# A change to a kernel

A Trainium2 kernel in raw Bass. Each change is traced through the code before it is run; then its result is given, and at the end why.

## The inputs

From the reference program:

~~~python
kernel_name = 'mk_macaron_d1_jaxref_r8_068b1b'
_drawn_inputs = setup_inputs
def setup_inputs(seed: int=0):
    np.random.seed(seed)
    _w = jnp.asarray
    def _L0_attn_setup():
        import jax, jax.numpy as jnp
        import numpy as np
        HEADS = 16
        PHI = (1.0 + np.sqrt(5.0)) / 2.0
        def phi_bias(L):
            pos = jnp.arange(L, dtype=jnp.float32) * PHI % 1.0
            dist = jnp.abs(pos[:, None] - pos[None, :])
            return jnp.log(jnp.exp(-dist) + 1e-08)
        key = jax.random.key(seed)
        k1, k2, k3, k4 = jax.random.split(key, 4)
        B, L, D = (2, 256, 128)
        x = jax.random.normal(k1, (B, L, D), dtype=jnp.float32)
        w_qkv = jax.random.normal(k2, (D, 3 * D), dtype=jnp.float32) * D ** (-0.5)
        w_proj = jax.random.normal(k3, (D, D), dtype=jnp.float32) * D ** (-0.5)
        b_proj = jax.random.normal(k4, (D,), dtype=jnp.float32) * 0.01
        return {'x': x, 'w_qkv': w_qkv, 'w_proj': w_proj, 'b_proj': b_proj}
    _L0_attn_in = _L0_attn_setup()
    def _L0_ffn_setup():
        import jax, jax.numpy as jnp
        import numpy as np
        DIM = 128
        HIDDEN = 512
        E = 8
        B, S = (2, 512)
        key = jax.random.key(seed)
        ks = jax.random.split(key, 8)
        sd = 1.0 / np.sqrt(DIM)
        sh = 1.0 / np.sqrt(HIDDEN)
        return {'x': jax.random.normal(ks[0], (B, S, DIM), dtype=jnp.float32), 'router_w': jax.random.uniform(ks[1], (DIM, E), jnp.float32, -sd, sd), 'router_b': jax.random.uniform(ks[2], (E,), jnp.float32, -sd, sd), 'w1': jax.random.uniform(ks[3], (E, DIM, 2 * HIDDEN), jnp.float32, -sd, sd), 'b1': jax.random.uniform(ks[4], (E, 2 * HIDDEN), jnp.float32, -sd, sd), 'w2': jax.random.uniform(ks[5], (E, HIDDEN, DIM), jnp.float32, -sh, sh), 'b2': jax.random.uniform(ks[6], (E, DIM), jnp.float32, -sh, sh)}
    _L0_ffn_in = _L0_ffn_setup()
    _d = {'L0_attn_x': _L0_attn_in['x'], 'L0_attn_w_qkv': _L0_attn_in['w_qkv'], 'L0_attn_w_proj': _L0_attn_in['w_proj'], 'L0_attn_b_proj': _L0_attn_in['b_proj'], 'L0_ffn_router_w': _L0_ffn_in['router_w'], 'L0_ffn_router_b': _L0_ffn_in['router_b'], 'L0_ffn_w1': _L0_ffn_in['w1'], 'L0_ffn_b1': _L0_ffn_in['b1'], 'L0_ffn_w2': _L0_ffn_in['w2'], 'L0_ffn_b2': _L0_ffn_in['b2']}
    _x0 = _d['L0_attn_x']
    _d['L0_attn_x'] = jax.random.normal(jax.random.fold_in(jax.random.key(seed), 1), (4, 1024, 128), dtype=_x0.dtype)
    del _x0
    return _d
def setup_inputs(seed=0):
    import zlib
    import numpy as np
    out = dict(_drawn_inputs(seed))
    spreads = {}
    factors = {'L0_attn_b_proj': 3.85, 'L0_ffn_b1': 3.219}
    for name, (base, spread) in spreads.items():
        noise = np.random.default_rng([zlib.crc32(name.encode()), seed]).standard_normal(out[name].shape)
        drawn = base * np.exp(spread * noise) if base else spread * noise
        out[name] = jnp.asarray(drawn.astype(out[name].dtype))
    for name, factor in factors.items():
        out[name] = (out[name] * factor).astype(out[name].dtype)
    return out
~~~

## The kernel

This version passes the check below. Parts that the changes do not touch are left out, as marked.

~~~python
from contextlib import ExitStack
import concourse.bass as bass
from concourse import mybir
P = 128
D = 128
B, L = 4, 1024
NTOK = B * L
NT = NTOK // P
HEADS, DH = 16, 8
NHEAD = B * HEADS
E, HID = 8, 512
ET = NT + E - 1
MAGIC = float(3 << 29)
MAGIC2 = float(3 << 30)
MIDDLE = NTOK // 2
CT = 8
CHUNKS = NT // CT
OFFS = 2 * P
KCOLS = NTOK // OFFS
EMPTY = P
ROW = 2 * D
W1 = 2 * HID + 2 * HID // P
KT = L // P
HALF = 512
QUART = 256
VW = DH + 1
COMBO = 9 * DH
BIAS0, BIASN = COMBO, 6 * KT
MAX0 = BIAS0 + BIASN
TROWS = MAX0 + 2
SLOTS = 5
PARTS = "mhl", "hml"
STORES = 4
SROWS = 4 * DH
DIMSTEP = HEADS * 2 * L
SLOTSTEP = DH * DIMSTEP
BATCHSTEP = SLOTS * SLOTSTEP
PBLK = L
AHEAD = 5
LEAD = 2
RUNUP = 10
EARLY = 4
XBUF = 4
NBUF = 4
LN_EPS = 1e-5
ALU = mybir.AluOpType
ACT = mybir.ActivationFunctionType
AX = mybir.AxisListType
F32 = mybir.dt.float32
# ... lines 50 to 63 stand in the diff
    def sb(self, name, shape, dt=F32):
        return self.ctx.enter_context(self.nc.sbuf_tensor(name, shape, dt))
    def ps(self, name, shape, dt=F32):
        return self.ctx.enter_context(self.nc.psum_tensor(name, shape, dt))
    def sem(self, name):
        return self.ctx.enter_context(self.nc.semaphore(name))
def store_rows(eng, d, g, n):
    to = d.stored[g.turn][0:NTOK].rearrange("(p t) r -> p t r", p=P)
    eng.dma_start(to[:, 4 * n:4 * n + 4, :], g.xn[:, 4 * n:4 * n + 4, :]).then_inc(g.s_put, 16)
def load_first_layer(sp, d, g, e):
    sp.dma_start(g.w1[:, e * W1:(e + 1) * W1], d.w1[:, e * W1:(e + 1) * W1]).then_inc(g.s_w, 16)
def load_second_layer(sp, d, g, e):
    sp.dma_start(g.w2[:, e * HID:(e + 1) * HID], d.w2[:, e * HID:(e + 1) * HID]).then_inc(g.s_w, 16)
def store_empty(eng, d, g):
    eng.dma_start(d.stored[g.turn][NTOK:, :], d.padding).then_inc(g.s_put, 16)
def load_rows(pool, d, g, i):
    pool.indirect_dma_start(
        out=g.xs[:, i % XBUF, :], out_offset=None, in_=d.stored[g.turn],
        in_offset=bass.IndirectOffsetOnAxis(ap=g.idx[:, i:i + 1], axis=0)).then_inc(g.s_xs[i % XBUF], 16)
def load_first_rows(pool, d, g):
    pool.wait_ge(g.s_put, 16 * (NT // 4 + 1))
    pool.wait_ge(g.s_idx, 1)
    for i in range(XBUF - 1):
        load_rows(pool, d, g, i)
class Plan:
    def __init__(self, m, tag, counts):
        self.near, self.pad, self.start, self.mine = (m.sb(f"{n}_{tag}", [P, E + 1]) for n in
                                                      ("near", "pad", "start", "mine"))
        self.at = m.sb(f"at_{tag}", [P, 1])
        self.before, self.eidf = m.sb(f"before_{tag}", [P, ET, E]), m.sb(f"eidf_{tag}", [P, ET])
        self.slot = m.sb(f"slot_{tag}", [P, 2, ET], F16)
        self.above, self.none = m.sb(f"above_{tag}", [P, ET]), m.sb(f"none_{tag}", [P, ET])
        self.s_cnt, self.s_slot, self.s_ids = (m.sem(f"s_{n}_{tag}") for n in ("cnt", "slot", "ids"))
        self.counts = counts
class Router:
    def __init__(self, nc, m, tag, g, psL, table):
        def sb(name, shape, dt=F32):
# ... lines 101 to 108 stand in the diff
        self.named = sb("named", [P, 2, KCOLS, CT], F16)
        self.hot_off = sb("hot_off", [P, 2, CT // 2, OFFS, 2], F16)
        self.hot_col = sb("hot_col", [P, 2, KCOLS, E, CT], F16)
        self.copy = sb("table", [P, OFFS], F16)
        self.table = table
        self.s_hot, self.s_in, self.s_copy = (m.sem(f"s_{n}_{tag}") for n in ("hots", "table", "tcopy"))
        self.iota = g.const[:, C_IOTA:C_IOTA + E].unsqueeze(1).to_broadcast([P, CT, E])
    def logits(self, c):
        s = c % 2
        return self.v.tensor_tensor(self.logit_[:, s],
                                    self.psL[c % len(self.psL)][:, 0:CT * E].rearrange("p (j e) -> p j e", e=E),
                                    self.g.br[:].unsqueeze(1).to_broadcast([P, CT, E]), ALU.add)
    def best(self, c):
        return self.v.tensor_reduce(self.best_[:, c % 2], self.logit_[:, c % 2], AX.X, ALU.max)
    def equal(self, c):
        s = c % 2
        return self.v.tensor_tensor(self.eq_[:, s], self.logit_[:, s],
                                    self.best_[:, s].unsqueeze(2).to_broadcast([P, CT, E]), ALU.is_equal)
    def number(self, c):
        return self.v.tensor_tensor(self.eq_[:, c % 2], self.eq_[:, c % 2], self.iota, ALU.mult)
    def pick(self, c):
# ... lines 130 to 154 stand in the diff
    def near(self, c):
        return self.v.tensor_scalar(self.near_[:, c % 2], self.rank_[:, c % 2], -float(OFFS - 1) / 2, MAGIC2,
                                    ALU.add, ALU.add)
    def split(self, c):
        s = c % 2
        self.v.tensor_scalar(self.col_[:, s], self.near_[:, s], -MAGIC2, None, ALU.add)
        return self.v.scalar_tensor_tensor(out=self.off_[:, s], in0=self.near_[:, s], scalar=-MAGIC2,
                                           in1=self.rank_[:, s], op0=ALU.add, op1=ALU.subtract)
    def one_column(self, c):
        s = c % 2
        return self.v.tensor_tensor(self.onek[:, s],
                                    self.g.marks[:, M_COL:M_COL + KCOLS * CT].rearrange("p (k j) -> p k j", j=CT),
                                    self.col_[:, s].unsqueeze(1).to_broadcast([P, KCOLS, CT]), ALU.is_equal)
    def name(self, c):
        s = c % 2
        value = self.g.marks[:, M_VAL + c * CT:M_VAL + (c + 1) * CT]
        return self.v.tensor_tensor(self.named[:, s], self.onek[:, s],
                                    value.unsqueeze(1).to_broadcast([P, KCOLS, CT]), ALU.mult)
    def mark_rows(self, c, lo=0, hi=CT):
        s = c % 2
        pairs = [P, (hi - lo) // 2, OFFS, 2]
        return self.v.tensor_tensor(self.hot_off[:, s, lo // 2:hi // 2],
                                    self.g.marks[:, M_OFF:M_OFF + OFFS * 2].rearrange("p (o b) -> p o b", b=2)
                                    .unsqueeze(1).to_broadcast(pairs),
                                    self.off_[:, s, lo:hi].rearrange("p (a b) -> p a b", b=2).unsqueeze(2)
                                    .to_broadcast(pairs), ALU.is_equal)
    def mark_columns(self, c, lo=0, hi=CT):
        s = c % 2
# ... lines 183 to 189 stand in the diff
        dve.drain()
        dve.wait_ge(p.s_cnt, 1)
        self.near(c)
        self.v.tensor_scalar(p.near[:, 0:E], p.counts[:, 0:E], float(P - 1) / 2, MAGIC, ALU.add, ALU.add)
        self.v.memset(p.pad[:, 0:1], 0.0)
        dve.drain()
        self.split(c)
        self.v.tensor_scalar(p.pad[:, 1:E + 1], p.near[:, 0:E], -MAGIC, None, ALU.add)
        dve.drain()
        dve.wait_ge(self.s_in, c - 1)
        self.one_column(c)
        self.v.tensor_tensor_scan(p.start[:], self.g.const[:, C_ONE:C_ONE + E + 1], p.pad[:], 0.0, ALU.mult, ALU.add)
        self.mark_rows(c, 0, h)
        dve.drain()
        self.name(c)
        self.v.tensor_tensor(p.mine[:, 0:E], p.start[:, 0:E], self.g.const[:, C_MASK:C_MASK + E], ALU.mult)
        self.mark_rows(c, h, CT)
        dve.drain()
        self.v.tensor_reduce(p.at[:], p.mine[:, 0:E], AX.X, ALU.add)
        self.mark_columns(c, 0, h).then_inc(self.s_hot, 1)
        self.mark_columns(c, h, CT).then_inc(self.s_hot, 1)
        dve.drain()
def use_group(nc, pe, r, xT, n):
    s, at = n // 2 % len(r.psL), n % 2 * 4 * E
    for j in range(4):
        last = nc.tensor.matmul(r.psL[s][:, at + j * E:at + (j + 1) * E], xT[:, n % 2, j * D:(j + 1) * D],
                                r.g.wr[:], start=True, stop=True)
    return last
# ... lines 218 to 229 stand in the diff
    pe.wait_ge(r.s_hot, c + 1)
    for j in range(CT):
        if c == CHUNKS - 1 and j == CT // 2:
            pe.wait_ge(r.s_hot, c + 2)
        last = nc.tensor.matmul(r.table, r.hot_col[:, c % 2, :, :, j].rearrange("p k e -> p (k e)"),
                                r.hot_off[:, c % 2, j // 2, :, j % 2], start=(c == 0 and j == 0),
                                stop=(c == CHUNKS - 1 and j == CT - 1), skip_group_check=True)
    last.then_inc(r.s_in, 1)
def copy_table(nc, act, r):
    act.wait_ge(r.s_in, CHUNKS)
    nc.scalar.copy(r.copy[:], r.table).then_inc(r.s_copy, 1)
def pick_tokens(nc, pe, p, r, ids):
    pe.wait_ge(r.s_copy, 1)
    pe.wait_ge(p.s_slot, 1)
    for h in range(2):
        last = nc.tensor.matmul(ids, r.copy[:, h * P:(h + 1) * P], p.slot[:, h, :], start=(h == 0), stop=(h == 1))
    last.then_inc(p.s_ids, 1)
def plan_tiles(nc, dve, g, p, ids):
    nc.vector.tensor_scalar(p.slot[:], g.const[:, C_SLOT:C_SLOT + 2 * ET].rearrange("p (h i) -> p h i", i=ET),
                            p.at[:], None, ALU.is_equal).then_inc(p.s_slot, 1)
    nc.vector.tensor_tensor(p.before[:], p.start[:, 1:E + 1].unsqueeze(1).to_broadcast([P, ET, E]),
                            g.const[:, C_TILE:C_TILE + ET].unsqueeze(2).to_broadcast([P, ET, E]), ALU.is_le)
    dve.drain()
    nc.vector.tensor_reduce(p.eidf[:], p.before[:], AX.X, ALU.add)
    dve.drain()
    nc.vector.tensor_scalar(g.eid[:], p.eidf[0:1, :], float(E - 1), None, ALU.min)
    dve.wait_ge(p.s_ids, 1)
    nc.vector.tensor_scalar(p.above[:], ids, 0.0, -1.0, ALU.is_gt, ALU.mult)
    nc.vector.tensor_scalar(p.none[:], ids, 0.0, g.const[:, C_DUMP:C_DUMP + 1], ALU.is_equal, ALU.mult)
    dve.drain()
    nc.vector.scalar_tensor_tensor(out=p.above[:], in0=ids, scalar=float(MIDDLE), in1=p.above[:],
                                   op0=ALU.add, op1=ALU.add)
    dve.drain()
    nc.vector.tensor_tensor(g.idx[:], p.above[:], p.none[:], ALU.add).then_inc(g.s_idx, 1)
    dve.drain()
def ready_first_tile(nc, dve, g):
    dve.wait_ge(g.s_w, 16 * (2 * E))
    e = dve.value_load(g.eid[0:1, 0:1], min_val=0, max_val=E - 1)
    nc.vector.tensor_copy(g.w1s[:, 0, :], g.w1[:, bass.ds(e * W1, W1)])
def halve_bias(nc, act, g):
    act.wait_ge(g.s_b2, 16)
    nc.scalar.mul(g.b2, g.b2, 0.5)
def run_up(nc, pe, g, r):
    for _ in range(RUNUP):
        nc.tensor.matmul(r.table, g.const[:, C_ONE:C_ONE + P], g.const[:, 0:OFFS], start=True, stop=True)
def phase_first(nc, d, g):
    groups = NT // 4
    with ExitStack() as ctx:
        m = Mem(nc, ctx)
        def sem(name):
            return m.sem(f"s_{name}_first")
        def sb(name, shape, dt=F32):
            return m.sb(f"{name}_first", shape, dt)
        def banks(name, count):
            return [m.ps(f"{name}{s}_first", [P, HALF]) for s in range(count)]
        stats, mv = sb("stats", [P, CHUNKS, CT, 6]), sb("mv", [P, CHUNKS, CT, 2])
        var, std, rstd, less = (sb(n, [P, CHUNKS, CT]) for n in ("var", "std", "rstd", "less"))
        xT = sb("xT", [P, 2, HALF])
        psT, psL = banks("psT", 2), banks("psL", CHUNKS)
# ... lines 289 to 291 left out
        s_upto, s_rank, s_small, s_marks, s_again, s_fill = (
            sem(n) for n in ("upto", "rank", "small", "marks", "again", "fill"))
# ... lines 294 to 296 left out
        router = Router(nc, m, "first", g, psL, psI[:, 0:OFFS])
# ... lines 298 to 301 left out
        def live(c):
            return 0 <= c < CHUNKS
# ... lines 304 to 313 left out
        def _(sp):
            load_early(sp, 0, 1)
            load_early(sp, 1, 1)
            sp.dma_start(g.const[:, 0:C_DIAG], d.const[:, 0:C_DIAG]).then_inc(s_small, 16)
# ... lines 318 to 320 left out
            sp.dma_start(g.marks[:], d.marks).then_inc(s_marks, 16)
# ... lines 322 to 340 left out
        def _(dve):
            def statistics(c, lo=0, hi=CT):
                for j in range(lo, hi):
                    nc.vector.bn_stats(stats[:, c, j, :], x_of(CT * c + j))
            def aggregate(c, lo=0, hi=CT):
                for j in range(lo, hi):
                    nc.vector.bn_aggr(mv[:, c, j, :], stats[:, c, j, :])
            def variance(c, lo=0, hi=CT):
                nc.vector.tensor_scalar(var[:, c, lo:hi], mv[:, c, lo:hi, 1], LN_EPS, None, ALU.add)\
                    .then_inc(s_var, 1)
            def inverse(c, count, lo=0, hi=CT):
                dve.wait_ge(s_std, count)
                nc.vector.reciprocal(rstd[:, c, lo:hi], std[:, c, lo:hi])
                dve.drain()
                nc.vector.scalar_tensor_tensor(out=less[:, c, lo:hi], in0=mv[:, c, lo:hi, 0], scalar=-1.0,
                                               in1=rstd[:, c, lo:hi], op0=ALU.mult, op1=ALU.mult).then_inc(s_rs, 1)
            def normalise_first():
                for j in range(4):
                    last = nc.vector.tensor_scalar(xn[:, j, 0:D], x_of(j), mv[:, 0, j, 0:1], rstd[:, 0, j:j + 1],
                                                   ALU.subtract, ALU.mult)
# ... lines 361 to 375 left out
            for c in (1, 2):
                dve.wait_ge(s_src[2 * c], 16)
                statistics(c)
                dve.drain()
                aggregate(c)
                dve.drain()
                variance(c)
                if c == 1:
                    inverse(1, 3)
            dve.wait_ge(s_small, 3 * 16)
            for t in range(0, CHUNKS + 1):
                choose, place = live(t), live(t - 1)
                if choose:
                    dve.wait_ge(s_used, 2 * t + 2)
                    router.logits(t)
                if place:
                    dve.wait_ge(s_rank, t)
                    router.row(t - 1)
                dve.drain()
                if t == CHUNKS:
                    router.place_last(dve, t - 1, plan)
                    break
                if choose:
                    router.best(t)
                if place:
                    router.rank(t - 1)
                if t == 0:
                    inverse(2, 4)
                dve.drain()
                if choose:
                    router.equal(t)
                if place:
                    router.near(t - 1)
                if t == 0:
                    dve.wait_ge(s_src[6], 16)
                    statistics(3)
                dve.drain()
                if choose:
                    router.number(t)
                if place:
                    router.split(t - 1)
                if t == 0:
                    aggregate(3)
                dve.drain()
                if choose:
                    router.pick(t)
                if place:
                    if t == 1:
                        dve.wait_ge(s_marks, 16)
                    router.one_column(t - 1)
                if t == 0:
                    variance(3)
# ... lines 428 to 435 stand in the diff
                if choose:
                    router.scan(t).then_inc(s_upto, 1)
                if t == 1:
                    inverse(3, 5)
                if place:
                    if t >= 3:
                        dve.wait_ge(router.s_in, t - 2)
                    router.mark_rows(t - 1)
                    router.mark_columns(t - 1).then_inc(router.s_hot, 1)
                dve.drain()
            plan_tiles(nc, dve, g, plan, ids)
            ready_first_tile(nc, dve, g)
        @block.tensor
        def _(pe):
            def unread(count, bank):
                for _ in range(count):
                    nc.tensor.matmul(bank[:, 0:OFFS], fill[:, 0:P], fill[:], start=True, stop=True)
            pe.wait_ge(s_fill, 1)
            unread(10, plan.counts)
            pe.wait_ge(s_small, 3 * 16)
            def turn(n):
                if n == 0:
                    pe.wait_ge(s_xn, 1)
                else:
                    pe.wait_ge(s_xa, n)
                if n >= 2:
                    pe.wait_ge(s_xT, n - 1)
                for j in range(4):
                    last = nc.tensor.transpose(psT[n % 2][:, j * D:(j + 1) * D], xn[:, 4 * n + j, 0:D], g.ident)
                last.then_inc(s_tp, 1)
                unread(1, plan.counts)
            def use(n):
                pe.wait_ge(s_xT, n + 1)
                use_group(nc, pe, router, xT, n).then_inc(s_used, 1)
                if n < groups - 1:
                    unread(1, plan.counts)
            def logits(c):
                for n in (2 * c, 2 * c + 1):
                    turn(n)
# ... lines 475 to 480 stand in the diff
            logits(1)
            rank(0)
            logits(2)
            rank(1)
            logits(3)
            rank(2)
            enter_chunk(nc, pe, router, 0)
            enter_chunk(nc, pe, router, 1)
            unread(2, psT[1])
            rank(3)
            count_tokens(nc, pe, router, plan)
            unread(1, psT[1])
            enter_chunk(nc, pe, router, 2)
            unread(4, psT[1])
            enter_chunk(nc, pe, router, 3)
            unread(1, psT[1])
            pick_tokens(nc, pe, plan, router, ids)
            run_up(nc, pe, g, router)
        @block.scalar
        def _(act):
            act.dma_start(g.wr[:], d.router_w).then_inc(s_small, 16)
            act.dma_start(g.br[:], d.router_b.partition_broadcast(P)).then_inc(s_small, 16)
            def normalise(n):
                s = n // 2
                for j in range(4):
                    k = n % 2 * 4 + j
                    last = nc.scalar.activation(xn[:, 4 * n + j, 0:D], x_of(4 * n + j), ACT.Identity,
                                                bias=less[:, s, k:k + 1], scale=rstd[:, s, k:k + 1])
                last.then_inc(s_xa, 1)
            def turned(n):
                act.wait_ge(s_tp, n + 1)
                if n >= 2:
                    act.wait_ge(s_used, n - 1)
                nc.scalar.copy(xT[:, n % 2, :], psT[n % 2][:]).then_inc(s_xT, 1)
            def root_of(c, count, lo=0, hi=CT):
                act.wait_ge(s_var, count)
                nc.scalar.activation(std[:, c, lo:hi], var[:, c, lo:hi], ACT.Sqrt).then_inc(s_std, 1)
            root_of(0, 1, 0, 4)
            root_of(0, 2, 4, 8)
            act.wait_ge(s_rs, 2)
            normalise(1)
            turned(0)
            turned(1)
            root_of(1, 3)
            for c in range(1, CHUNKS):
                act.wait_ge(s_rs, c + 2)
                for n in (2 * c, 2 * c + 1):
                    normalise(n)
                if c + 1 < CHUNKS:
                    root_of(c + 1, c + 3)
                for n in (2 * c, 2 * c + 1):
                    turned(n)
            halve_bias(nc, act, g)
            copy_table(nc, act, router)
            nc.scalar.activation(warm[:], g.const[0:1, 0:1], ACT.Sigmoid)
def phase_attend(nc, d, g):
    groups = NT // 4
    with ExitStack() as ctx:
# ... lines 539 to 544 left out
        g.part = part = g.big[:, 2 * KT * PBLK - groups * 2 * 3 * HALF // 2:].bitcast(BF16)\
# ... lines 546 to 554 left out
        s_hi, s_less1, s_mid, s_less2, s_lo = (
            m.sem(f"s_{n}_attend") for n in ("hi", "less1", "mid", "less2", "lo"))
# ... lines 557 to 565 left out
        def piece(n, z, name):
            return part[:, n, z, PARTS[z].index(name), :]
# ... lines 568 to 587 left out
        def _(pool):
            for n in range(groups):
                pool.wait_ge(s_xn, n + 1)
                rows = x[:, 4 * n:4 * n + 4, :]
                nc.gpsimd.tensor_tensor(rows, rows, g.bproj[:].unsqueeze(1).to_broadcast([P, 4, D]), ALU.add)
        @block.vector
        def _(dve):
            nc.vector.tensor_scalar(minus[:], g.ident, -1.0, None, ALU.mult).then_inc(s_prep, 1)
            nc.vector.tensor_scalar(g.wqkv[:, 0:D], g.wqkv[:, 0:D], float(DH) ** -0.5, None, ALU.mult)\
# ... lines 597 to 601 left out
            for t in range(-2, groups):
                n, s = t + 1, (t + 1) % 2
                if live(n):
                    if n >= 2:
                        dve.wait_ge(s_tp, n - 1)
                    for j in range(4):
                        last = nc.vector.tensor_scalar(
                            xn[:, s, j * D:(j + 1) * D], x[:, 4 * n + j, :],
                            mv[:, s, j, 0:1], rstd[:, s, j:j + 1], ALU.subtract, ALU.mult)
# ... lines 611 to 729 left out
def phase_experts(nc, d, g, tag):
    to = d.results[tag]
    with ExitStack() as ctx:
# ... lines 733 to 757 left out
        def _(sp):
            if tag == "a":
                sp.dma_start(g.const[:, C_DIAG:], d.const[:, C_DIAG:]).then_inc(g.s_later, 16)
# ... lines 761 to 818 left out
        def _(dve):
            def expert(i):
                return dve.value_load(g.eid[0:1, bass.ds(i, 1)], min_val=0, max_val=E - 1)
            def step(i, r, at, q):
# ... lines 823 to 834 left out
                if live(at, 1):
# ... lines 836 to 840 left out
                    last = nc.vector.scalar_tensor_tensor(
                        out=y[:, 1 - s, :], in0=psY[1 - s][:, 0:D], scalar=0.5, in1=more,
                        op0=ALU.mult, op1=ALU.add)
                    last.then_inc(S["y"], 1)
                if live(at, 0):
                    if later(at, 0, 2):
                        dve.wait_ge(S["yp"], i - 1)
                    for c in range(4):
# ... lines 849 to 851 left out
                        last = nc.vector.scalar_tensor_tensor(
                            out=hid[:, s, c * P:(c + 1) * P], in0=psA[s][:, c * P:(c + 1) * P],
                            scalar=w1s[:, s, 2 * HID + c:2 * HID + c + 1],
                            in1=sig[:, s, c * P:(c + 1) * P], op0=ALU.add, op1=ALU.mult)
# ... lines 856 to 886 left out
    lo = (HEADS - 2 + side) * KT
# ... lines 888 to 894 left out
def load_num(sp, d, g, b, lo=0, hi=HEADS):
    sums = d.sums.rearrange("(b h) e t -> b h e t", h=HEADS)
    sp.dma_start(g.num[lo * DH:hi * DH, b % 2, :], sums[b, lo:hi, 0:DH, :]).then_inc(g.s_num_in[b], 16)
# ... lines 898 to 905 left out
def store_parts(eng, d, g, n, z):
    for slot, parts in (((0, "mhl"), (3, "h")), ((0, "hml"), (3, "hm")))[z]:
        first = g.part[:, n, z, PARTS[z].index(parts), :]
# ... lines 909 to 926 left out
def phase_attention_last(nc, d, g):
    with ExitStack() as ctx:
# ... lines 929 to 949 left out
        groups = NT // 4
# ... lines 951 to 956 left out
        pickhead = g.const[:, C_DIAG:C_DIAG + KT * P]
# ... lines 958 to 965 left out
        s_used, s_upto, s_rank, s_read = (m.sem(f"s_{n}_last") for n in ("used", "upto", "rank", "read"))
        router = Router(nc, m, "last", g, psL, psV[:, 0:OFFS])
        plan = Plan(m, "last", psL[CHUNKS % 2])
# ... lines 969 to 975 left out
        def steps(eng, step, lo, hi):
# ... lines 977 to 981 left out
            for i in range(N - NBUF, hi):
# ... lines 983 to 1078 left out
        def _(pe):
# ... lines 1080 to 1199 left out
            def unread(count):
                for _ in range(count):
                    nc.tensor.matmul(psD[0][:, 0:OFFS], g.const[:, C_ONE:C_ONE + P], g.const[:, 0:OFFS],
# ... lines 1203 to 1241 left out
        def _(dve):
# ... lines 1243 to 1272 left out
            def divide_last(n):
# ... lines 1274 to 1279 left out
                nc.vector.tensor_tensor(aT[:, n % 2, :], g.num[:, (B - 1) % 2, n % 2 * HALF:(n % 2 + 1) * HALF],
                                        psD[n % 2][:], ALU.mult).then_inc(s_aT_last, 1)
# ... lines 1282 to 1294 left out
            def inverse(c):
# ... lines 1296 to 1299 left out
                nc.vector.scalar_tensor_tensor(out=less[:, s, :], in0=mv[:, s, :, 0], scalar=-1.0,
                                               in1=rstd[:, s, :], op0=ALU.mult, op1=ALU.mult).then_inc(s_rs, 1)
            def normalise(n):
                s = n // 2 % 2
                for j in range(4):
                    k = n % 2 * 4 + j
                    last = nc.vector.tensor_scalar(
                        xn[:, 4 * n + j, 0:D], xt[:, 4 * n + j, :],
                        mv[:, s, k, 0:1], rstd[:, s, k:k + 1], ALU.subtract, ALU.mult)
                last.then_inc(s_xn, 1)
            def inverse_root(s):
                nc.vector.tensor_scalar(bits[:], var[:, s, :].bitcast(I32), 1, None, ALU.logical_shift_right)
                nc.vector.tensor_scalar(half_var[:], var[:, s, :], -0.5, None, ALU.mult)
                dve.drain()
                nc.vector.tensor_scalar(rstd[:, s, :].bitcast(I32), bits[:], -1.0, float(0x5f3759df),
                                        ALU.mult, ALU.add)
                for _ in range(3):
                    dve.drain()
                    nc.vector.tensor_tensor(root[:], rstd[:, s, :], rstd[:, s, :], ALU.mult)
                    dve.drain()
                    nc.vector.tensor_tensor(root[:], root[:], half_var[:], ALU.mult)
                    dve.drain()
                    nc.vector.scalar_tensor_tensor(out=rstd[:, s, :], in0=root[:], scalar=1.5,
                                                   in1=rstd[:, s, :], op0=ALU.add, op1=ALU.mult)
                dve.drain()
            def prepare_early(c):
                for n in (2 * c, 2 * c + 1):
                    new_x(n)
                    dve.drain()
                    statistics(n)
                dve.drain()
                aggregate(c)
                dve.drain()
                variance(c)
                dve.drain()
                inverse_root(c % 2)
                for n in (2 * c, 2 * c + 1):
                    normalise(n)
            def route(choose=None, place=None, fresh=None):
                if choose is not None:
                    dve.wait_ge(s_used, 2 * choose + 2)
                    router.logits(choose)
                if place is not None:
                    dve.wait_ge(s_rank, place + 1)
                    router.row(place).then_inc(s_read, 1)
                if fresh is not None:
                    new_x(2 * fresh)
                dve.drain()
                if place == CHUNKS - 1:
                    router.place_last(dve, place, plan)
                    return
                if choose is not None:
                    router.best(choose)
                if place is not None:
                    router.rank(place)
                if fresh is not None:
                    statistics(2 * fresh)
                dve.drain()
                if choose is not None:
                    router.equal(choose)
                if place is not None:
                    router.near(place)
                if fresh is not None:
                    new_x(2 * fresh + 1)
                dve.drain()
                if choose is not None:
                    router.number(choose)
                if place is not None:
                    router.split(place)
                if fresh is not None:
                    statistics(2 * fresh + 1)
                dve.drain()
                if choose is not None:
                    router.pick(choose)
                if place is not None:
                    router.one_column(place)
                if fresh is not None:
                    aggregate(fresh)
# ... lines 1378 to 1385 stand in the diff
                    variance(fresh).then_inc(s_var, 1)
                dve.drain()
                if choose is not None:
                    router.scan(choose).then_inc(s_upto, 1)
                if place is not None:
                    if place >= 2:
                        dve.wait_ge(router.s_in, place - 1)
                    router.mark_rows(place)
                    router.mark_columns(place).then_inc(router.s_hot, 1)
                dve.drain()
            steps(dve, step, -2, N - 1)
            prepare_early(0)
            prepare_early(1)
            route(choose=0)
            new_x(4)
            dve.drain()
            statistics(4)
            new_x(5)
            reciprocals(B - 1)
            dve.drain()
            statistics(5)
            dve.drain()
            aggregate(2)
            dve.drain()
            variance(2).then_inc(s_var, 1)
            divide_last(6)
            divide_last(7)
            inverse(2)
            route(choose=1, place=0, fresh=3)
            inverse(3)
            normalise(6)
            route(choose=2, place=1)
            route(choose=3, place=2)
            route(place=3)
            plan_tiles(nc, dve, g, plan, ids)
            ready_first_tile(nc, dve, g)
        @block.scalar
        def _(act):
            def step(i, r, at, q):
                for n in range(16):
                    if live(at, 0):
                        act.wait_ge(s_t, 16 * i + n + 1)
                        if n == 0 and later(at, 0, 2):
                            act.wait_ge(s_pv, i - 1)
                        if n == 0 and at in (0, 1):
                            for b in (2 * at, 2 * at + 1):
                                act.wait_ge(g.s_out[b], 32 * STORES)
                        kt, half = n // 2, n % 2
                        lo = kt * PBLK + half * HALF
                        nc.scalar.activation(prob[r % 2][:, lo:lo + HALF], psE[BANK[16 * (r % NBUF) + n]][:],
                                             ACT.Exp).then_inc(s_exp, 1)
                    if n == 0 and r % 2 == 1 and live(at, -2):
# ... lines 1438 to 1450 left out
            def between(at, p):
# ... lines 1452 to 1455 left out
                if (at, p) == (N, 3):
                    nc.scalar.activation(warm[:], g.const[0:1, 0:1], ACT.Sqrt)
# ... lines 1458 to 1471 left out
            nc.scalar.activation(warm[:], g.const[0:1, 0:1], ACT.Exp)
# ... lines 1473 to 1486 left out
            nc.scalar.activation(warm[:], g.const[0:1, 0:1], ACT.Sigmoid)
        @block.gpsimd
        def _(pool):
# ... lines 1490 to 1492 left out
            diag = g.const[:, C_DIAG:C_DIAG + KT * P].rearrange("p (k q) -> p k q", q=P)
            def step(i, r, at, q):
# ... lines 1495 to 1504 left out
                if live(at, 0):
                    if not live(at, 1):
                        pool.wait_ge(s_pv, i - 1)
                    nc.gpsimd.tensor_copy(
                        vst[r % 2][:, :, 0:DH].unsqueeze(1),
                        g.v[:, bass.ds(i, 1), :, :]).then_inc(s_vst, 1)
                    for h in range(2):
                        pool.wait_ge(s_exp, 16 * i + 8 * (h + 1))
                        dst = diag_blocks(prob[r % 2], h)
                        nc.gpsimd.tensor_tensor(dst, dst, diag[:, 4 * h:4 * h + 4, :],
                                                ALU.mult).then_inc(s_diag, 1)
# ... lines 1516 to 1533 left out
            def divide(n):
# ... lines 1535 to 1540 left out
                nc.gpsimd.tensor_tensor(aT[:, n % 2, :], g.num[:, b % 2, c], g.each[:, b % 2, c], ALU.mult)\
# ... lines 1542 to 1548 left out
def build(nc, ins, out):
    d, g = Names(), Names()
    d.x, d.w_qkv, d.w_proj, d.b_proj, d.router_w, d.router_b = ins[0:6]
    d.w1, d.w2, d.b2, d.const, d.padding, d.pickhead, d.qbias, d.kbias, d.marks = ins[6:15]
# ... lines 1553 to 1559 left out
    with ExitStack() as ctx:
        m = Mem(nc, ctx)
        g.rows = m.sb("rows", [P, NT * ROW])
        g.xn = g.rows[:].rearrange("p (t r) -> p t r", r=ROW)
        g.xt = g.xn[:, :, D:]
        g.const = m.sb("const", [P, C_END])
        g.ident = g.const[:, C_ID:C_ID + P]
# ... lines 1567 to 1572 left out
        g.marks = m.sb("marks", [P, M_END], F16)
# ... lines 1574 to 1599 left out
            g.kop = [am.sb(f"kop{n}", [TROWS, L], BF16) for n in range(NBUF)]
            g.maxop = [am.sb(f"maxop{n}", [P, 2, HALF], BF16) for n in range(NBUF)]
            g.s_mop = [am.sem(f"s_mop{n}") for n in range(NBUF)]
            g.s_op = [am.sem(f"s_op{n}") for n in range(NBUF)]
            g.s_init = am.sem("s_init")
            g.s_out = [am.sem(f"s_out{b}") for b in range(B)]
            g.nmax = [am.sb(f"nmax{s}", [P, KT]) for s in range(2)]
            g.s_s, g.s_max = am.sem("s_s"), am.sem("s_max")
            phase_attend(nc, d, g)
            experts("b")
            g.w1, g.w2 = g.big[:, 0:E * W1], g.big[:, E * W1:E * (W1 + HID)]
            g.b2 = g.big[:, E * (W1 + HID):E * (W1 + HID + D)]
            g.w1s = g.big[:, E * (W1 + HID + D):E * (W1 + HID + D) + 2 * W1].rearrange("p (s w) -> p s w", s=2)
            phase_attention_last(nc, d, g)
        phase_experts(nc, d, g, "b")
def kernel(L0_attn_x, L0_attn_w_qkv, L0_attn_w_proj, L0_attn_b_proj, L0_ffn_router_w, L0_ffn_router_b,
           L0_ffn_w1, L0_ffn_b1, L0_ffn_w2, L0_ffn_b2):
    import numpy as np
    import ml_dtypes
    import concourse.bacc as bacc
    from concourse.bass_utils import run_bass_kernel_spmd
    bf16 = ml_dtypes.bfloat16
    phi = np.float32((1.0 + np.sqrt(5.0)) / 2.0)
    pos = (np.arange(L, dtype=np.float32) * phi) % np.float32(1.0)
    order = np.argsort(pos, kind="stable")
    p = pos[order]
    def parts(a):
        hi = a.astype(bf16)
        mid = (a - hi.astype(np.float32)).astype(bf16)
        lo = (a - hi.astype(np.float32) - mid.astype(np.float32)).astype(bf16)
        return hi, mid, lo
    tile = np.arange(L) // P
    qbias = np.zeros((6, KT, L), bf16)
    kbias = np.zeros((6 * KT + 2, L), bf16)
    for t in range(KT):
        sign = np.where(tile <= t, np.float32(1), np.float32(-1))
        for a, part in enumerate(parts(p)):
            qbias[a, t] = (sign * part.astype(np.float32)).astype(bf16)
            qbias[3 + a, t] = (-sign).astype(bf16)
            kbias[a * KT + t] = (tile == t).astype(bf16)
            kbias[(3 + a) * KT + t] = np.where(tile == t, part.astype(np.float32), np.float32(0)).astype(bf16)
    kbias[6 * KT:] = np.ones((2, L), bf16)
    const = np.zeros((P, C_END), np.float32)
    const[:, C_ID:C_ID + P] = np.eye(P)
    const[:, C_TRI:C_TRI + P] = np.triu(np.ones((P, P)), 1)
    const[:, C_ONE:C_ONE + P] = 1.0
    pickhead = np.zeros((HEADS, KT, KT, HEADS, DH), np.float32)
    for h in range(HEADS):
        for k in range(KT):
            pickhead[h, k, k, h] = 1.0
    padding = np.zeros((EMPTY, ROW), np.float32)
    for t in range(KT):
# ... lines 1652 to 1658 stand in the diff
    for h in range(2):
        const[:, C_SLOT + h * ET:C_SLOT + (h + 1) * ET] = \
            (np.arange(ET) - (np.arange(P) // E * 2 + h)[:, None]) * P
    token = np.arange(P)[:, None] * NT + np.arange(NT)
# ... lines 1663 to 1669 stand in the diff
    def tiled(a):
        return np.ascontiguousarray(a.reshape(NT, P, D).transpose(1, 0, 2)).reshape(P, NT * D)
    arrays = {
        "x": tiled(np.asarray(L0_attn_x)[:, order, :]),
        "w_qkv": w_qkv, "w_proj": np.asarray(L0_attn_w_proj),
        "b_proj": np.asarray(L0_attn_b_proj),
        "router_w": np.asarray(L0_ffn_router_w), "router_b": np.asarray(L0_ffn_router_b),
        "w1": np.concatenate([np.asarray(L0_ffn_w1).transpose(1, 0, 2),
                              np.asarray(L0_ffn_b1).reshape(E, 2 * HID // P, P).transpose(2, 0, 1)],
                             axis=2).reshape(P, E * W1),
        "w2": np.ascontiguousarray(np.asarray(L0_ffn_w2).reshape(E, HID // P, P, D).transpose(2, 0, 1, 3))
                .reshape(P, E * HID),
        "b2": np.asarray(L0_ffn_b2).reshape(E * D),
        "const": const, "padding": padding, "pickhead": pickhead.reshape(P, KT * P),
        "qbias": qbias.reshape(6 * KT, L), "kbias": kbias,
        "marks": marks,
    }
    arrays = {f"in_{n}": np.ascontiguousarray(a) for n, a in arrays.items()}
    nc = bacc.Bacc("TRN2", target_bir_lowering=False, num_devices=1)
    ins = [nc.dram_tensor(n, a.shape, mybir.dt.from_np(a.dtype), kind="ExternalInput").ap()
           for n, a in arrays.items()]
    out = nc.dram_tensor("out_x", (NTOK, D), F32, kind="ExternalOutput").ap()
    build(nc, ins, out)
    r = run_bass_kernel_spmd(nc, [arrays], core_ids=[0])
    y = np.asarray(r.results[0]["out_x"]).reshape(P, NT, D).transpose(1, 0, 2).reshape(B, L, D)
    back = np.empty_like(order)
    back[order] = np.arange(L)
    return y[:, back, :]
~~~

## The check

Each version is built for the chip and then run in the instruction-level simulator with its race detector on. The run must end, and the outputs must be finite and agree with the reference within bounds. A version can fail by a data race, a semaphore race, a deadlock, NaN or inf, wrong values, a read of memory that it has not written, or a refusal by the build. The simulator fills memory that was never written with NaN and refuses most reads of bytes that still belong to an earlier tile.

## Change 1, to the kernel above

~~~diff
--- before.py
+++ after.py
@@ -50,14 +50,17 @@
 BF16 = mybir.dt.bfloat16
 F16 = mybir.dt.float16
 I32 = mybir.dt.int32
-C_ID, C_TRI, C_ONE, C_IOTA, C_CARRY, C_TILE = 0, 128, 256, 384, 392, 464
+C_ID, C_TRI, C_ONE, C_IOTA, C_CARRY, C_TILE = 0, 128, 256, 384, 392, 472
 C_DUMP = C_TILE + ET
 C_MASK = C_DUMP + 1
 C_SLOT = C_MASK + E
 C_DIAG = C_SLOT + 2 * ET
 C_END = C_DIAG + KT * P
 M_OFF, M_COL, M_VAL = 0, OFFS * 2, OFFS * 2 + KCOLS * CT
-M_END = M_VAL + NT
+M_TRI = M_VAL + NT
+M_ONE = M_TRI + P
+M_END = M_ONE + P
+LAST = CT + 1
 class Mem:
     def __init__(self, nc, ctx):
         self.nc, self.ctx = nc, ctx
@@ -101,8 +104,7 @@
             return m.sb(f"{name}_{tag}", shape, dt)
         self.v, self.g, self.psL = nc.vector, g, psL
         self.logit_, self.eq_, self.row_ = (sb(n, [P, 2, CT, E]) for n in ("logit", "eq", "row"))
-        self.hot_, self.upto = sb("hot", [P, 2, E, CT + 1]), sb("upto", [P, 2, E, CT + 1])
-        self.hot16_ = sb("hot16", [P, 2, E, CT], F16)
+        self.hot_, self.upto = (sb(n, [P, 2, E, CT + 2], F16) for n in ("hot", "upto"))
         self.best_, self.pick_, self.rank_, self.near_ = (sb(n, [P, 2, CT]) for n in ("best", "pick", "posr", "near8"))
         self.off_, self.col_ = (sb(n, [P, 2, CT], F16) for n in ("off", "col"))
         self.onek = sb("onek", [P, 2, KCOLS, CT], F16)
@@ -130,25 +132,21 @@
         return self.v.tensor_reduce(self.pick_[:, c % 2], self.eq_[:, c % 2], AX.X, ALU.min)
     def hot(self, c):
         s = c % 2
-        return self.v.tensor_tensor(self.hot_[:, s, :, 1:CT + 1].rearrange("p e j -> p j e"), self.iota,
+        if c < 2:
+            self.v.memset(self.hot_[:, s, :, 0:2], 0.0)
+        return self.v.tensor_tensor(self.hot_[:, s, :, 2:CT + 2].rearrange("p e j -> p j e"), self.iota,
                                     self.pick_[:, s].unsqueeze(2).to_broadcast([P, CT, E]), ALU.is_equal)
     def carry(self, c):
         s = c % 2
-        if c == 0:
-            return self.v.memset(self.hot_[:, s, :, 0], 0.0)
-        return self.v.tensor_copy(self.hot_[:, s, :, 0], self.upto[:, 1 - s, :, CT])
-    def hot16(self, c):
-        s = c % 2
-        return self.v.tensor_tensor(self.hot16_[:, s].rearrange("p e j -> p j e"), self.iota,
-                                    self.pick_[:, s].unsqueeze(2).to_broadcast([P, CT, E]), ALU.is_equal)
+        return self.v.tensor_copy(self.hot_[:, s, :, 1], self.upto[:, 1 - s, :, LAST])
     def scan(self, c):
         s = c % 2
         return self.v.tensor_tensor_scan(
-            self.upto[:, s].rearrange("p e j -> p (e j)"), self.g.const[:, C_CARRY:C_CARRY + (CT + 1) * E],
+            self.upto[:, s].rearrange("p e j -> p (e j)"), self.g.const[:, C_CARRY:C_CARRY + (CT + 2) * E],
             self.hot_[:, s].rearrange("p e j -> p (e j)"), 0.0, ALU.mult, ALU.add)
     def row(self, c):
         s = c % 2
-        return self.v.tensor_tensor(self.row_[:, s], self.hot_[:, s, :, 1:CT + 1].rearrange("p e j -> p j e"),
+        return self.v.tensor_tensor(self.row_[:, s], self.hot_[:, s, :, 2:CT + 2].rearrange("p e j -> p j e"),
                                     self.psL[c % len(self.psL)][:, CT * E:2 * CT * E].rearrange("p (j e) -> p j e", e=E), ALU.mult)
     def rank(self, c):
         return self.v.tensor_reduce(self.rank_[:, c % 2], self.row_[:, c % 2], AX.X, ALU.add)
@@ -183,7 +181,7 @@
         part = [P, KCOLS, E, hi - lo]
         return self.v.tensor_tensor(self.hot_col[:, s, :, :, lo:hi],
                                     self.named[:, s, :, lo:hi].unsqueeze(2).to_broadcast(part),
-                                    self.hot16_[:, s, :, lo:hi].unsqueeze(1).to_broadcast(part), ALU.mult)
+                                    self.hot_[:, s, :, 2 + lo:2 + hi].unsqueeze(1).to_broadcast(part), ALU.mult)
     def place_last(self, dve, c, p):
         h = CT // 2
         self.rank(c)
@@ -218,12 +216,12 @@
 def rank_chunk(nc, pe, r, c):
     s, at = c % 2, CT * E
     out = r.psL[c % len(r.psL)][:, at:at + CT * E].rearrange("p (j e) -> p j e", e=E)
-    nc.tensor.matmul(out, r.g.const[:, C_TRI:C_TRI + P],
-                     r.hot_[:, s, :, 1:CT + 1].rearrange("p e j -> p j e"), start=True, stop=False)
-    return nc.tensor.matmul(out, r.g.const[:, C_ONE:C_ONE + P],
-                            r.upto[:, s, :, 0:CT].rearrange("p e j -> p j e"), start=False, stop=True)
+    nc.tensor.matmul(out, r.g.marks[:, M_TRI:M_TRI + P],
+                     r.hot_[:, s, :, 2:CT + 2].rearrange("p e j -> p j e"), start=True, stop=False)
+    return nc.tensor.matmul(out, r.g.marks[:, M_ONE:M_ONE + P],
+                            r.upto[:, s, :, 1:CT + 1].rearrange("p e j -> p j e"), start=False, stop=True)
 def count_tokens(nc, pe, r, p):
-    last = nc.tensor.matmul(p.counts[:, 0:E], r.g.const[:, C_ONE:C_ONE + P], r.upto[:, (CHUNKS - 1) % 2, :, CT],
+    last = nc.tensor.matmul(p.counts[:, 0:E], r.g.marks[:, M_ONE:M_ONE + P], r.upto[:, (CHUNKS - 1) % 2, :, LAST],
                             start=True, stop=True)
     last.then_inc(p.s_cnt, 1)
 def enter_chunk(nc, pe, r, c):
@@ -428,8 +426,8 @@
                 dve.drain()
                 if choose:
                     router.hot(t)
-                    router.carry(t)
-                    router.hot16(t)
+                    if t > 0:
+                        router.carry(t)
                 if place:
                     router.name(t - 1)
                 dve.drain()
@@ -475,6 +473,8 @@
                 for n in (2 * c, 2 * c + 1):
                     use(n)
             def rank(c):
+                if c == 0:
+                    pe.wait_ge(s_marks, 16)
                 pe.wait_ge(s_upto, c + 1)
                 rank_chunk(nc, pe, router, c).then_inc(s_rank, 1)
             logits(0)
@@ -1378,8 +1378,8 @@
                 dve.drain()
                 if choose is not None:
                     router.hot(choose)
-                    router.carry(choose)
-                    router.hot16(choose)
+                    if choose > 0:
+                        router.carry(choose)
                 if place is not None:
                     router.name(place)
                 if fresh is not None:
@@ -1652,7 +1652,7 @@
         pt = p[t * P:(t + 1) * P].astype(np.float64)
         const[:, C_DIAG + t * P:C_DIAG + (t + 1) * P] = np.exp(-2.0 * np.maximum(0.0, pt[None, :] - pt[:, None]))
     const[:, C_IOTA:C_IOTA + E] = np.arange(E) - E
-    const[:, C_CARRY:C_CARRY + (CT + 1) * E] = np.tile([0.0] + [1.0] * CT, E)
+    const[:, C_CARRY:C_CARRY + (CT + 2) * E] = np.tile([0.0, 0.0] + [1.0] * CT, E)
     const[:, C_TILE:C_TILE + ET] = np.arange(ET) * P
     const[:, C_DUMP] = NTOK + np.arange(P) - MIDDLE
     const[:, C_MASK:C_MASK + E] = (np.arange(P) % E)[:, None] == np.arange(E)
@@ -1663,7 +1663,9 @@
     marks = np.zeros((P, M_END), np.float16)
     marks[:, M_OFF:M_COL] = np.repeat(-np.arange(OFFS), 2)
     marks[:, M_COL:M_VAL] = np.repeat(np.arange(KCOLS) * OFFS, CT)
-    marks[:, M_VAL:] = token - MIDDLE + (token >= MIDDLE)
+    marks[:, M_VAL:M_TRI] = token - MIDDLE + (token >= MIDDLE)
+    marks[:, M_TRI:M_ONE] = np.triu(np.ones((P, P)), 1)
+    marks[:, M_ONE:] = 1.0
     w_qkv = np.asarray(L0_attn_w_qkv).copy()
     by_dim = w_qkv[:, :2 * D].reshape(D, 2, HEADS, DH).transpose(0, 1, 3, 2)
     w_qkv[:, :2 * D] = by_dim.reshape(D, 2 * D)
~~~

### Trace

1. The diff, hunk by hunk.
- Constants: `C_TILE` moves from 464 to 472, and every later `C_` offset moves by 8. `M_TRI`, `M_ONE`, `M_END` and `LAST = CT + 1 = 9` are defined.
- Router buffers: `hot_` and `upto` become F16 `[P, 2, E, 10]`; `hot16_` goes.
- `hot`: memsets columns 0:2 when c < 2 and writes the marks to columns 2:10.
- `carry`: writes column 1 from `upto[..., LAST]`; its memset and `hot16` go.
- `scan` and `row`: widths and columns change.
- `mark_columns`: reads `hot_` columns 2:10.
- `rank_chunk`, `count_tokens`: the stationary operand moves from F32 `const` to F16 `marks`.
- First loop and `route`: carry only when t > 0, no `hot16`.
- PE: `pe.wait_ge(s_marks, 16)` before rank 0.
- Host: the carry mask and the `marks` fill.

2. Constant layout. The mask needs (8 + 2) * 8 = 80 columns, 392 to 471, and `C_TILE` is 472. `C_DUMP`, `C_MASK`, `C_SLOT` and `C_DIAG` derive from it, on host and device alike. `M_COL` = 512, `M_VAL` = 512 + 16*8 = 640, `M_TRI` = 640 + 32 = 672, `M_ONE` = 800, `M_END` = 928. The slice `M_VAL:M_TRI` has 32 columns, matching `token` with NT = 32. The triangle and the ones have 128 columns each. No overlap.

3. Do the scan values survive the extra column? The host mask per expert is [0, 0, 1 x 8].
- At j = 0, 0 * state + 0 = 0 cuts off the previous expert.
- At j = 1, 0 * 0 + carry = carry.
- At j = 2..9 the state adds each mark.
So `upto[1:9]` holds the exclusive counts for the eight tokens and `upto[9]` the inclusive total. `rank_chunk` reads `1:CT + 1`, that is columns 1 to 8; `carry` and `count_tokens` read column 9. The indices agree with the old 0:8 and 8.

4. First writes of the pad and carry columns.
- c = 0, s = 0: `memset(hot_[:, 0, :, 0:2])` zeroes both, and no carry follows.
- c = 1, s = 1: the memset zeroes both, then `carry(1)` copies `upto[:, 0, :, 9]` into column 1.
- c = 2: no memset; column 0 of slot 0 is still zero and column 1 is replaced from `upto[:, 1, :, 9]`.
- c = 3: the same in slot 1.
Scan reads all ten columns, and all have been written under that name. The "last" router repeats this with its own buffers, since `route(choose=0)` also goes through `hot(0)`.

5. At c = 1, can the memset of column 1 land after `carry(1)`? Both are Vector instructions with no drain between. The order is memset, `tensor_tensor` into 2:10, `tensor_copy` into column 1. The Trainium skill gives the Vector queue as strict FIFO and says that an unheld op waits for the pipe to empty, calling it an output hazard; it warns that this does not secure a read after a write. Here there is only a write after a write, with a whole instruction in between. The copy does not read the memset bytes, and its source `upto` was drained earlier. The following `dve.drain()` precedes the scan. The final value is the carry. What remains is whether the detector demands a drain for this pair, which the printed lines do not show.

6. Slot reuse, now that `mark_columns` reads `hot_` instead of `hot16_`. At t = 1, `mark_columns(0)` reads slot 0 and `dve.drain()` ends the trip. At t = 2, `hot(2)` writes slot 0 after several more drains. On PE, `rank_chunk(0)` reads `hot_` and `upto` slot 0; at t = 2 DVE has passed `dve.wait_ge(s_rank, 2)` before `hot(2)` and `scan(2)`, so ranks 0 and 1 are complete. At t = 3, `s_rank >= 3` covers slot 1. `route(choose=2, place=1)` waits `s_rank >= 2`, the same count. At the end `place_last` reads slot 1, which nobody rewrites. `count_tokens` reads `upto` slot 1 after rank 3, so behind the `s_upto >= 4` wait. Closed by those counts.

7. Does PE read `marks` before the DMA lands? The only earlier wait on it was DVE's at t == 1. Rank 0 is the first PE reader and now has `pe.wait_ge(s_marks, 16)`; later ranks and `count_tokens` follow on the same queue. The load increments by 16 once, so both engines wait for the full count. Could this wait hang? DVE's t = 0 work and PE's logits do not need `marks`, and the load stands in the SP stream early. SP lines 318 to 320 are unseen, but DVE had to meet the same semaphore already. In the last phase PE issues no such wait; the table was loaded in the earlier phase, whose DVE and PE both waited for it, and no printed line rewrites it.

8. Precision and operand types. The marks in `hot_` are 0 and 1; `upto`, from which its carry column is copied, is at most 32 tokens per partition; the triangle and the ones are 0 and 1. All are exact in F16, and the skill says Vector computes in FP32 and matmul accumulates FP32 in PSUM. Both operands of each ranking matmul are now F16, so the pair is consistent. The count reaches 4096 only in PSUM. The old `hot16` already wrote F16 from the same F32 comparison. The scan takes an F32 mask, F16 marks and an F16 output, all in SBUF; the skill says stream elements are converted on load. A builder restriction on an F16 scan result is not shown.

9. Alignment: F16 column 1 starts on 2 bytes, allowed by the element-size rule. `marks` at 672 and 800 starts at bytes 1344 and 1600. The moving operand steps within its partition only. PSUM regions, start and stop flags are unchanged.

10. Space. `marks` grows by 256 * 2 = 512 bytes and `const` by 32 bytes for all phases. The router shrinks from 2 * 576 + 256... corrected by counting both slots: `hot_` and `upto` were 2*8*9*4 = 576 bytes each, 1152, plus `hot16_` 256, so 1408; now 2 * 320 = 640. Router phases shrink; the attention and expert phases grow by 544 bytes. Their total cannot be formed, and the growth is small.

11. Weighing. Values, slots and waits all close. The riskiest new access is the carry copy over the memset column at c = 1, which Vector's FIFO order and the drain before the scan settle. The lesser risks are the F16 scan at build and the 544 bytes. The forecast is that the version passes.

Verdict before the run: it passes the check (chance of passing: 77 in 100).

### Result

The version failed with a data race.

~~~text
RaceCondition: Single-core race (core 0)
WRITE(hot_first) without proper synchronization with prior op WRITE(hot_first) which is DVE instruction #101, but this WRITE is only synchronized with DVE instructions through #100.
Prior Instruction I-248 : DVE Memset out=[dt.uint32@hot_first_set+40:[[80, 128], [5, 8]]] mode=Const constant=0 
Current Instruction I-250 : DVE TensorCopy out=[dt.float16@hot_first_set+81:[[160, 128], [10, 8]]] in=[dt.float16@upto_first_set+9:[[160, 128], [10, 8]]] 
~~~

## Trying a fix

Step 5 named this pair: I-248 is the memset of slot 1's columns 0:2 in `hot(1)`, I-250 the copy of column 1 at element 81. FIFO order did not satisfy the detector. The clearing must be drained before `carry(1)`; doing both slots in `hot(0)` puts drains between, in both routers.

~~~diff
--- before.py
+++ after.py
@@ -133,6 +133,6 @@
     def hot(self, c):
         s = c % 2
-        if c < 2:
-            self.v.memset(self.hot_[:, s, :, 0:2], 0.0)
+        if c == 0:
+            self.v.memset(self.hot_[:, :, :, 0:2], 0.0)
         return self.v.tensor_tensor(self.hot_[:, s, :, 2:CT + 2].rearrange("p e j -> p j e"), self.iota,
                                     self.pick_[:, s].unsqueeze(2).to_broadcast([P, CT, E]), ALU.is_equal)
~~~

The memset in `hot(0)` now clears both slots, and a `dve.drain()` stands between it and `carry(1)` in the first loop and in `route`. Slot 1 has no earlier reader in either router, and its pad column stays zero for chunks 1 and 3. The memset names 32 elements per partition and no new space. `scan(0)` precedes the reported copy, so its F16 form has built; later F16 ranking reads are the remaining, small risk. Chance of passing: 90 in 100.

The patched version passed the check.

The run confirms that the existing drains order the clearing before `carry(1)`, and that the F16 scan and ranking pass in both routers; the patched version was not run on a chip. The patch cures the fault without a new drain or wait. One memset in `hot(0)` replaces two, so slot 1 is cleared one chunk sooner, and no part of the change is given up. The edit in `hot` serves both routers, so no other place needs mending.

## Why change 1 failed

To this checker, issue order on the Vector engine does not by itself order two overlapping writes, even with an instruction between them. The rule comes from the message. Before the change, `carry` issued either its memset or its copy.

Chip harm is unclear. The Trainium skill's VectorE page measures stale reads where one Vector instruction directly follows the writer with no semaphore, and one intervening Vector instruction removed them. Here the pair is two writes with a `tensor_tensor` between, and neither version was run on a chip. A late memset would zero the carried counts.

The trace in hindsight. Step 5 reached the exact pair and left open "whether the detector demands a drain for this pair". Step 11 then treated that as settled by "Vector's FIFO order and the drain before the scan". That drain orders both writes before the scan, but not against each other.

Step 5 also turned a page around. It said that "an unheld op waits for the pipe to empty"; the VectorE page says that a next op that is not held starts earlier, and it denies that the pipe flush makes data visible. FIFO issue was thus taken for completion order.

The printed diff showed the risk: it put both writes into one undrained stage at `c = 1`, while the printed Vector code drains between its dependent steps. The overlap that the step found needed a drain or a wait to close it, and the failing version has none there. The patched version puts the clearing a whole chunk ahead, so that drains already in the code stand between it and the copy.

To carry over. When an initialising memset is widened or moved, check every later write to the same bytes on the same Vector queue for a drain or wait between the two; this checker does not accept queue order, even with an instruction between.
